# A change to a kernel

A Trainium2 kernel in raw Bass. Each change is traced through the code before it is run; then its result is given, and at the end why.

## The inputs

The reference program's inputs, by name, type and shape:

~~~text
L0_attn_hidden_states: float32 [8, 512, 128]
L0_attn_norm_w: float32 [128]
L0_attn_in_proj_w: float32 [128, 5152]
L0_attn_conv_w: float32 [3072, 4]
L0_attn_conv_b: float32 [3072]
L0_attn_dt_bias: float32 [32]
L0_attn_A_log: float32 [32]
L0_attn_D: float32 [32]
L0_attn_gate_norm_w: float32 [2048]
L0_attn_out_proj_w: float32 [2048, 128]
L0_ffn_ln1_g: float32 [128]
L0_ffn_ln1_b: float32 [128]
L0_ffn_w1: float32 [512, 128]
L0_ffn_b1: float32 [512]
L0_ffn_ln2_g: float32 [512]
L0_ffn_ln2_b: float32 [512]
L0_ffn_w2: float32 [128, 512]
L0_ffn_b2: float32 [128]
~~~

## The kernel

This version passes the check below. Parts that the changes do not touch are left out, as marked.

~~~python
from contextlib import ExitStack
import concourse.bass as bass
from concourse import mybir
F32 = mybir.dt.float32
F32R = mybir.dt.float32r
BF16 = mybir.dt.bfloat16
ALU = mybir.AluOpType
ACT = mybir.ActivationFunctionType
AX_X = mybir.AxisListType.X
P = 128
NB, S, DM = 8, 512, 128
H, HP, G, NS, KW = 32, 64, 8, 64, 4
DI = H * HP
CH = S // P
NCH = NB * CH
UNITS, R = G // 2, 4
SLOTS = UNITS * R
TILES = 10
CONVS = 6
HID = 512
HT = HID // P
EPS = 1e-5
MAGIC = 1.5 * 2.0 ** 23
Z0, X0, B0, C0, DT0 = 0, DI, 2 * DI, 2 * DI + G * NS, 2 * DI + 2 * G * NS
DPROJ = DT0 + H
PLAN = [[2, 3], [0, 1], [4], [5]]
CONV_ORDER = [(q, t) for q in range(UNITS) for r in range(R) for t in PLAN[r]]
NCONV = len(CONV_ORDER)
def tap_numbers():
    found, n = {}, 0
    for q in range(UNITS):
        for r in range(R):
            for shift in range(1, KW):
                for t in PLAN[r]:
                    found[q, t, shift] = n
                    n += 1
    return found
TAP = tap_numbers()
NTAP = len(TAP)
LAG_SSD, LAG_M, LAG_STATE, LAG_Y, LAG_SUM, LAG_VAR, LAG_FACTOR, LAG_NORM, LAG_OUT = 4, 5, 6, 7, 8, 12, 13, 14, 15
QUANT_SLOT = 7
XN_SLOT = 8
XO_SLOT = LAG_OUT
def back(b, n, lag):
    m = n - lag
    while m < 0:
        b, m = b - 1, m + SLOTS
    if isinstance(b, int) and not 0 <= b < NB:
        return None
    return b, m
def following(b):
    return None if isinstance(b, int) and b + 1 >= NB else b + 1
def misc_plan():
    plan = []
    for q in range(UNITS):
        for r in range(R):
            n = 4 * q + r
            plan.append((n, "xt", LAG_SSD, 0))
            plan.append((n, "s", LAG_STATE, 0))
            if r == 0:
                plan.append((n, "var", LAG_VAR, 0))
            if r == 1:
                plan.append((n, "bt", LAG_M, 0))
                plan += [(n, "cb", LAG_M, 0), (n, "cb", LAG_M, 1)]
                plan.append((n, "rbc", LAG_FACTOR, 0))
            if n == XO_SLOT:
                plan.append((n, "xo", SLOTS, 0))
            if n == XN_SLOT:
                plan.append((n, "xn", 0, 0))
    return plan
MISC = misc_plan()
PROJ = [(4 * q + r, t) for q in range(UNITS) for r in range(R) for t in PLAN[r] + ["z"]]
assert len(PROJ) % 2 == 0
def proj_position(n, t):
    return PROJ.index((n, t))
assert len(MISC) % 2 == 0
def build(nc, hid_in, norm_w, in_w, conv_w, conv_b, dt_bias, a_log, d_skip, gnorm_w, out_w,
          ln1_g, ln1_b, w1, b1, ln2_g, ln2_b, w2, b2, out):
    ctx = ExitStack()
    with ctx:
        def sb(name, shape, dt=F32):
            return ctx.enter_context(nc.sbuf_tensor(name, shape, dt))
        def pb(name, shape, dt=F32):
            return ctx.enter_context(nc.psum_tensor(name, shape, dt))
        def sem(name):
            return ctx.enter_context(nc.semaphore(name))
        ident4 = sb("ident4", [P, S])
        ident = ident4[:, 0:P]
        ident_b = sb("ident_b", [P, P], BF16)
        sel = sb("sel", [96, SLOTS, 2 * P], BF16)
        blockones = sb("blockones", [P, 2])
        neghalf = sb("neghalf", [P, 8])
        inv_dm = sb("inv_dm", [P, 8])
        eps_c = sb("eps_c", [P, 8])
        one_c = sb("one_c", [P, 1])
        w_hi = sb("w_hi", [P, UNITS, TILES, P], F32R)
        w_lo = sb("w_lo", [P, UNITS, TILES, P], F32R)
        wdt_hi = sb("wdt_hi", [P, H], F32R)
        wdt_lo = sb("wdt_lo", [P, H], F32R)
        w_out = sb("w_out", [P, SLOTS, DM])
        nw = sb("nw", [P, 1])
        cw = sb("cw", [P, UNITS, CONVS, KW])
        cb_bias = sb("cb_bias", [P, UNITS, CONVS])
        dskip = sb("dskip", [P, SLOTS])
        gnw = sb("gnw", [P, SLOTS])
        dtb = sb("dtb", [P, H])
        alog = sb("alog", [P, H])
        aexp = sb("aexp", [P, 2, H])
        w1t = sb("w1t", [P, HID])
        w2t = sb("w2t", [P, HID])
        fg1 = sb("fg1", [P, 1])
        fb1 = sb("fb1", [P, 1])
        fg2 = sb("fg2", [P, HT])
        fb2 = sb("fb2", [P, HT])
        dt_all = sb("dt_all", [P, NCH, H])
        da_parts = sb("da_parts", [96, NB * S], BF16)
        pr_parts = sb("pr_parts", [96, NB * S], BF16)
        xn_dram = nc.dram_tensor("xn_scratch", (P, NCH, DM), F32, kind="Internal").ap()
        res_dram = nc.dram_tensor("residual_scratch", (P, NCH, DM), F32, kind="Internal").ap()
        x1_dram = nc.dram_tensor("x1_scratch", (P, NCH, DM), F32, kind="Internal").ap()
        xn_hi = sb("xn_hi", [P, 2, S], F32R)
        xn_lo = sb("xn_lo", [P, 2, S], F32R)
        xn_stage = sb("xn_stage", [P, CH, DM])
        r_stage = sb("r_stage", [P, CH, DM])
        conv = sb("conv", [P, 4, S])
        bt = sb("bt", [P, CH, P])
        chan = sb("chan", [P, 2 * CONVS - 1, S])
        gate = sb("gate", [P, R, S])
        cbs = sb("cbs", [P, 2, S])
        lm = sb("lm", [P, 4, 2, S])
        xdt = sb("xdt", [P, 4, S])
# ... lines 132 to 144 left out
        def xn_of(ring, b):
            return ring[:, bass.ds(b % 2, 1), :].rearrange("p a s -> p (a s)")
        def chan_of(q, t):
            return 0 if t == 0 else 1 + (CONVS - 1) * (q % 2) + t - 1
# ... lines 149 to 208 left out
        gate_done = sem("gate_done")
        cb_ready = sem("cb_ready")
        cb_copied = sem("cb_copied")
        bt_ready = sem("bt_ready")
        bt_copied = sem("bt_copied")
# ... lines 214 to 219 left out
        pend_done = sem("pend_done")
        m_done = sem("m_done")
        s_ready = sem("s_ready")
        hstep = sem("hstep")
# ... lines 224 to 272 left out
        def after(eng, s, per, b, i):
            if isinstance(b, int) and b * per + i + 1 <= 0:
                return
            eng.wait_ge(s, b * per + (i + 1))
        def raw_t(i):
            return work[:, 1024 * i:1024 * i + 1024].rearrange("p (c d) -> p c d", d=DM)
        qw, qt = conv[:, 0:2, :], conv[:, 2:4, :]
        ones = xn_stage[:, 0, :]
        qs = xn_stage[:, 1, :]
        fx = cbs[:, :, :].rearrange("p a (c d) -> p a c d", d=DM)
        fres = gflat.rearrange("p (c d) -> p c d", d=DM)
        fxn = xdt[:, 0, :].rearrange("p (c d) -> p c d", d=DM)
# ... lines 285 to 298 left out
        def ffn_steps(step, loop):
            for i in range(-1, 2):
                step(i, i % 2, i // 2)
            with loop(1, NB // 2 - 1) as k:
                step(k * 2, 0, k)
                step(k * 2 + 1, 1, k)
            for i in range(NB - 2, NB + 2):
                step(i, i % 2, i // 2)
        def there(i, shift):
            return not isinstance(i, int) or 0 <= i + shift < NB
        def reach(eng, s, value, per, more=0):
            if isinstance(value, int) and value * per + more <= 0:
                return
            eng.wait_ge(s, value * per + more)
        def tile_sources(q):
            found = []
            bsrc = raw_w2[:, P * q:P * q + P]
            csrc = raw_w2[:, G * NS + P * q:G * NS + P * q + P]
            found.append((0, (bsrc, lambda w: w[:, q, 0, :])))
            found.append((1, (csrc, lambda w: w[:, q, 1, :])))
            for t0, at in ((2, X0), (CONVS, Z0)):
                src = raw_w[:, at + 512 * q:at + 512 * q + 512].rearrange("p (a r d) -> p r a d", a=2, r=R)
                found.append((t0, (src, lambda w, t0=t0: w[:, q, t0:t0 + R, :].rearrange("p r (a d) -> p r a d", a=2))))
            return found
        NSMALL = 3 + 2 * UNITS * 4 + 4 + 4
        def misc_position(kind, n, k=0):
            return [j for j, x in enumerate(MISC) if x[0] == n and x[1] == kind][k]
        def misc_of(kind, n, k=0):
            return misc_bank[misc_position(kind, n, k) % 2][:, :]
        block = ctx.enter_context(nc.Block())
# ... lines 329 to 368 left out
            def batch(b):
                if following(b) is not None:
                    sp.wait_ge(xnt_ready, b + 1)
                    sp.dma_start(xn_stage[:, :, :], xn_dram[:, bass.ds((b + 1) * CH, CH), :]).then_inc(staged, 16)
                if not (isinstance(b, int) and b == 0):
                    sp.wait_ge(x1_done, b)
                    sp.dma_start(x1_dram[:, bass.ds((b - 1) * CH, CH), :], r_stage[:, :, :]).then_inc(x1_stored, 16)
                    sp.wait_ge(x1_stored, b * 16)
                if not (isinstance(b, int) and b == NB):
                    sp.dma_start(r_stage[:, :, :], res_dram[:, bass.ds(b * CH, CH), :]).then_inc(res_loaded, 16)
# ... lines 379 to 387 left out
            def store(j):
                sp.wait_ge(f_out, j + 1)
                sp.dma_start(out_v[bass.ds(j, 1)].rearrange("b p c d -> p (b c) d"), fres[:, bass.ds(j * CH, CH), :]).then_inc(f_stored, 16)
            def step(i, par, k):
                if there(i, 1):
                    reach(sp, f_xn, i, CH)
                    sp.dma_start(fx[:, 1 - par, :, :], x1_dram[:, bass.ds((i + 1) * CH, CH), :]).then_inc(f_loaded[1 - par], 16)
                if isinstance(i, int) and i == -1:
                    sp.dma_start(bias1[:, :], b1.rearrange("(o h) -> o h", o=1).broadcast_to([P, HID])).then_inc(b_load, 16)
                if isinstance(i, int) and i == 0:
                    sp.dma_start(bias2[:, :], b2.rearrange("(o h) -> o h", o=1).broadcast_to([P, DM])).then_inc(b_load, 16)
                    sp.dma_start(fres, x1_dram).then_inc(b_load, 16)
                if there(i, -2):
                    store(i - 2)
# ... lines 402 to 404 left out
        def _(gp):
# ... lines 406 to 459 left out
            def slot(b, n):
                q, r = divmod(n, R)
                if back(b, n, LAG_NORM) is not None:
# ... lines 463 to 466 left out
                    gp.tensor_tensor(gated[:, v % 2, m % R, :], gated[:, v % 2, m % R, :], rbs[:, :], ALU.mult).then_inc(normed, 1)
                ssd = back(b, n, LAG_M)
                if ssd is not None:
                    bb, m = ssd
                    mq, mr = divmod(m, R)
                    after(gp, xdt_done, SLOTS, bb, m)
                    after(gp, scanned, 2 * SLOTS, bb, 2 * m + 1)
                    after(gp, s_ready, SLOTS, bb, m - 2)
                    for a in range(2):
                        ldec = (lm[:, mr, a, :].rearrange("p (c i) -> p c i", c=CH)[:, 0:CH - 1, P - 1:P]
                                .broadcast_to([P, CH - 1, HP]))
                        gp.tensor_tensor(xw[:, mr % 2, :, HP * a:HP * a + HP],
                                         xdt[:, mr, :].rearrange("p (c d) -> p c d", c=CH)[:, 0:CH - 1, HP * a:HP * a + HP],
                                         ldec, ALU.mult).then_inc(xw_done, 1)
                    after(gp, cb_copied, 2 * UNITS, bb, 2 * mq + 1)
                    after(gp, xw_done, 2 * SLOTS, bb, 2 * m + 1)
                    gp.tensor_tensor(lm[:, mr, :, :], lm[:, mr, :, :], cbs[:, :, :], ALU.mult).then_inc(m_done, 1)
                yy = back(b, n, LAG_SUM)
                if yy is not None and yy[1] % R > 0:
                    bb, m = yy
                    after(gp, sq_done, SLOTS, bb, m)
                    after(gp, ssum_step, 3 * UNITS, bb, 3 * (m // R) + m % R - 2)
# ... lines 489 to 522 left out
        def _(act):
# ... lines 524 to 526 left out
            act.wait_ge(w_norm, 1)
            act.activation(wdt_hi[:, :], raw_w2[:, DT0 - 4096:DT0 - 4096 + H], ACT.Copy).then_inc(w_split_dt, 1)
            act.wait_ge(w_norm, 2)
            for q in range(UNITS):
                for t0, src in tile_sources(q):
                    act.activation(src[1](w_hi), src[0], ACT.Copy).then_inc(whi, 1)
            for b in range(NB):
                act.wait_ge(xn_t, b + 1)
                if b >= 2:
                    act.wait_ge(dt_mm, b - 1)
                act.activation(xn_hi[:, b % 2, :], bank[b % 2][:, :], ACT.Copy).then_inc(xnhi, 1)
            act.wait_ge(dtstep_v, 2)
            act.activation(aexp[:, :, :], aexp[:, :, :], ACT.Exp).then_inc(dtstep_a, 1)
# ... lines 540 to 543 left out
            for i in range(NB):
                act.wait_ge(da_t, i + 1)
                act.activation(da_parts[:, S * i:S * i + S], bank[i % 2][0:96, 0:S // 2].bitcast(BF16), ACT.Copy).then_inc(da_copied, 1)
            act.wait_ge(wo_loaded, 16 * 2 * UNITS)
            act.wait_ge(small_loaded, NSMALL * 16)
            for k in range(SLOTS):
                act.activation(w_out[:, k, :], w_out[:, k, :], ACT.Copy, scale=gnw[:, k:k + 1]).then_inc(wo_scaled, 1)
            act.wait_ge(pr_split, 5)
            act.wait_ge(res_stored, 64)
            act.wait_ge(xnt_ready, 1)
            act.activation(xn_hi[:, 0, :], bank[6][:, :], ACT.Copy).then_inc(hi_done, 1)
            def slot(b, n):
                q, r = divmod(n, R)
                real = not (isinstance(b, int) and b == NB)
                if real:
                    for t in PLAN[r]:
                        ci = CONV_ORDER.index((q, t))
                        after(act, proj_ready, NCONV, b, ci)
                        after(act, silu_done, NCONV, b, ci - 4)
                        act.activation(conv[:, ci % 4, :], proj_bank[proj_position(n, t) % 2][:, :], ACT.Identity,
                                       scale=cw[:, q, t, KW - 1:KW], bias=cb_bias[:, q, t:t + 1]).then_inc(acc_init, 1)
                prev = back(b, n, 1)
                if prev is not None:
                    bb, m = prev
                    pq, prr = divmod(m, R)
                    for t in PLAN[prr]:
                        i = CONV_ORDER.index((pq, t))
                        after(act, tap, NTAP, bb, TAP[pq, t, KW - 1])
                        if t == 0:
                            after(act, bt_ready, UNITS, bb, pq - 1)
                            after(act, cb_ready, 2 * UNITS, bb, 2 * (pq - 1) + 1)
                        elif t == 1:
                            after(act, cdec_done, SLOTS, bb, 4 * (pq - 2) + 3)
                        else:
                            after(act, skipped, SLOTS, bb, 4 * (pq - 2) + t - 2)
                        act.activation(chan[:, chan_of(pq, t), :], conv[:, i % 4, :], ACT.Silu).then_inc(silu_done, 1)
                st = back(b, n, LAG_STATE + 1)
                if st is not None:
                    bb, m = st
                    after(act, hstep, 3 * SLOTS, bb, 3 * m + 2)
                    after(act, y_ready, SLOTS, bb, m - 2)
                    for a in range(2):
                        half = slice(HP * a, HP * a + HP)
                        act.activation(hbd[half, m % 2, :, half], hpk[half, m % 2, :, :], ACT.Copy).then_inc(hbd_done, 1)
                yy = back(b, n, LAG_SUM)
                if yy is not None:
                    bb, m = yy
                    after(act, gated_done, SLOTS, bb, m)
                    v = m // R
                    if m % R == 0:
                        after(act, var_ready, UNITS, bb, v - 2)
                        after(act, ssum_step, 3 * UNITS, bb, 3 * v - 1)
                        dst = ssum[:, v % 2, :]
                    else:
                        after(act, ssum_step, 3 * UNITS, bb, 3 * v + m % R - 2)
                        dst = sq[:, :]
                    act.activation(dst, gated[:, v % 2, m % R, :], ACT.Square).then_inc(sq_done, 1)
                if r == 1 and back(b, n, LAG_FACTOR) is not None:
                    bb, m = back(b, n, LAG_FACTOR)
                    v = m // R
                    after(act, rstd_done, UNITS, bb, v)
                    after(act, rbc_ready, UNITS, bb, v - 1)
                    act.activation(rexp[:, :, :], rtok[:, :].unsqueeze(2).broadcast_to([P, 2 * CH, HP]), ACT.Copy).then_inc(rexp_done, 1)
                ssd = back(b, n, LAG_SSD)
                if n == XN_SLOT and following(b) is not None:
                    after(act, xnt_ready, 1, b, 1)
                    act.activation(xn_of(xn_hi, following(b)), misc_of("xn", n), ACT.Copy).then_inc(hi_done, 1)
                if n == XO_SLOT - 1 and back(b, n, SLOTS) is not None:
                    bb, _ = back(b, n, SLOTS)
                    after(act, out_step, SLOTS, bb, SLOTS - 1)
                    after(act, xo_ready, 1, bb, -1)
                    act.activation(ocm[:, :], out_bank[:, :], ACT.Copy).then_inc(out_copied, 1)
                if r == 0 and back(b, n, LAG_VAR) is not None:
                    bb, m = back(b, n, LAG_VAR)
                    v = m // R
                    after(act, var_ready, UNITS, bb, v)
                    after(act, rstd_done, UNITS, bb, v - 1)
                    act.activation(vtok[:, :], misc_of("var", n)[:, 0:2 * CH], ACT.Identity, scale=1.0 / (DI // G),
                                   bias=eps_c[:, 0:1]).then_inc(var_copied, 1)
                if r == 1 and back(b, n, LAG_M) is not None:
                    bb, m = back(b, n, LAG_M)
                    v = m // R
                    after(act, bt_ready, UNITS, bb, v)
                    after(act, s_ready, SLOTS, bb, m - 1)
                    act.activation(bt[:, :, :], misc_of("bt", n).rearrange("p (c d) -> p c d", c=CH), ACT.Copy).then_inc(bt_copied, 1)
                    for a in range(2):
                        after(act, cb_ready, 2 * UNITS, bb, 2 * v + a)
                        after(act, m_done, SLOTS, bb, m - 1)
                        act.activation(cbs[:, a, :], misc_of("cb", n, a), ACT.Copy).then_inc(cb_copied, 1)
                if ssd is not None:
                    bb, m = ssd
                    after(act, z_ready, SLOTS, bb, m)
                    after(act, gated_done, SLOTS, bb, m - 4)
                    act.activation(gate[:, m % R, :], proj_bank[proj_position(n, "z") % 2][:, :], ACT.Silu).then_inc(gate_done, 1)
                if r == 1 and back(b, n, LAG_FACTOR) is not None:
                    bb, m = back(b, n, LAG_FACTOR)
                    v = m // R
                    after(act, rbc_ready, UNITS, bb, v)
                    after(act, normed, SLOTS, bb, 4 * v - 1)
                    act.activation(rbs[:, :], misc_of("rbc", n), ACT.Copy).then_inc(rbc_copied, 1)
            for n in range(SLOTS):
                slot(0, n)
            with act.Fori(1, NB - 1) as b:
                for n in range(SLOTS):
                    slot(b, n)
            for b in (NB - 1, NB):
                for n in range(SLOTS):
                    slot(b, n)
                    if (b, n) == (NB, QUANT_SLOT):
                        act.wait_ge(q_load, 32)
                        for k in range(2):
                            act.activation(qt[:, k, :], qw[:, k, :], ACT.Abs, accum_out=qs[:, k:k + 1]).then_inc(q_abs, 1)
            for k in range(2):
                act.wait_ge(q_t, k + 1)
                act.activation((w1t, w2t)[k][:, :], bank[k][:, :], ACT.Copy).then_inc(q_copied, 1)
            def step(i, par, k):
                if there(i, 0):
                    for c in range(CH):
                        reach(act, f_h, i, CH, c + 1)
                        reach(act, f_nt, i, HT, -HT)
                        act.activation(fge[:, par, c, :], fh[:, c, :], ACT.Gelu).then_inc(f_gelu, 1)
                if there(i, 1):
                    reach(act, f_t, i, 1, 2)
                    reach(act, f_mm1, i, CH, CH)
                    act.activation(fxt, bank[0][:, :], ACT.Identity, scale=fg1[:, :], bias=fb1[:, :]).then_inc(f_tcopy, 1)
                if there(i, -1):
                    for t in range(HT):
                        reach(act, f_nt, i, HT, t + 1 - HT)
                        reach(act, f_mm2, i, 1, -1)
                        act.activation(fnt[:, t, :], bank[3 + t % 2][:, :], ACT.Identity, scale=fg2[:, t:t + 1],
                                       bias=fb2[:, t:t + 1]).then_inc(f_ntcopy, 1)
            act.wait_ge(xo_ready, NB)
            ffn_steps(step, act.Fori)
        @block.vector
        def _(dve):
            V = nc.vector
            dve.wait_ge(x_loaded, 64)
            for i in range(4):
                V.tensor_reduce(stat[:, 8 * i:8 * i + 8], xg[i], AX_X, ALU.add).then_inc(mean_sum, 1)
            dve.wait_ge(mean_sum, 4)
            V.tensor_scalar(stat[:, 32:64], stat[:, 0:32], 1.0 / DM, None, ALU.mult).then_inc(mean_sum, 1)
            dve.wait_ge(mean_sum, 5)
            for i in range(4):
                V.tensor_tensor(xc[i], xg[i],
                                stat[:, 32 + 8 * i:40 + 8 * i].unsqueeze(2).broadcast_to([P, 8, DM]),
                                ALU.subtract).then_inc(cent, 1)
            for i in range(4):
                dve.wait_ge(sqd, i + 1)
                V.tensor_reduce(stat[:, 64 + 8 * i:72 + 8 * i], raw_t(i), AX_X, ALU.add).then_inc(sq_sum, 1)
            dve.wait_ge(w_loaded, 32)
            dve.wait_ge(small_loaded, NSMALL * 16)
            V.tensor_scalar(raw_w2, raw_w2, nw[:, :], None, ALU.mult).then_inc(w_norm, 1)
            V.tensor_scalar(raw_w, raw_w, nw[:, :], None, ALU.mult).then_inc(w_norm, 1)
            for i in range(4):
                dve.wait_ge(rr_pool, 8 * i + 8)
                V.tensor_tensor(raw_t(i), xc[i],
                                stat[:, 192 + 8 * i:200 + 8 * i].unsqueeze(2).broadcast_to([P, 8, DM]),
                                ALU.mult).then_inc(t_done, 1)
# ... lines 702 to 718 left out
            def chain(ins):
                nonlocal step
                step += 1
                ins.then_inc(dtstep_v, 1)
                dve.wait_ge(dtstep_v, step)
# ... lines 724 to 787 left out
            def slot(b, n):
                q, r = divmod(n, R)
                real = not (isinstance(b, int) and b == NB)
                ssd, state, yy = back(b, n, LAG_SSD), back(b, n, LAG_STATE), back(b, n, LAG_Y)
                def scans():
                    bb, m = ssd
                    after(dve, y_ready, SLOTS, bb, m - 4)
                    for a in range(2):
                        after(dve, bc_ready, 3 * SLOTS, bb, 3 * m + a)
                        V.tensor_tensor_scan(lm[:, m % R, a, :], bc_bank[(3 * m + a) % 2][:, :], ident4[:, :], 0.0,
                                             ALU.mult, ALU.add).then_inc(scanned, 1)
                def x_times_dt():
                    bb, m = ssd
                    mq, mr = divmod(m, R)
                    after(dve, xt_ready, SLOTS, bb, m)
                    dt_b = (dt_all[:, bass.ds(bb * CH, CH), 8 * mq + mr:8 * mq + mr + 5:4]
                            .unsqueeze(3).broadcast_to([P, CH, 2, HP]))
                    V.tensor_tensor(xdt[:, mr, :].rearrange("p (c a d) -> p c a d", c=CH, a=2),
                                    misc_of("xt", n).rearrange("p (c a d) -> p c a d", c=CH, a=2),
                                    dt_b, ALU.mult).then_inc(xdt_done, 1)
                def taps(shift):
                    for t in PLAN[r]:
                        ci, i = CONV_ORDER.index((q, t)), proj_position(n, t)
                        if shift == 1:
                            after(dve, acc_init, NCONV, b, ci)
                        else:
                            after(dve, tap, NTAP, b, TAP[q, t, shift - 1])
                        V.scalar_tensor_tensor(out=conv[:, ci % 4, shift:S], in0=proj_bank[i % 2][:, 0:S - shift],
                                               scalar=cw[:, q, t, KW - 1 - shift:KW - shift],
                                               in1=conv[:, ci % 4, shift:S], op0=ALU.mult, op1=ALU.add).then_inc(tap, 1)
                def state_step(c):
                    bb, m = state
                    sbank = misc_of("s", n)
                    if c == 0:
                        after(dve, s_ready, SLOTS, bb, m)
                        after(dve, hbd_done, 2 * SLOTS, bb, 2 * (m - 2) + 1)
                        V.tensor_copy(hpk[:, m % 2, 0, :], sbank[:, 0:NS]).then_inc(hstep, 1)
                    else:
                        after(dve, hstep, 3 * SLOTS, bb, 3 * m + c - 1)
                        V.scalar_tensor_tensor(out=hpk[:, m % 2, c, :], in0=hpk[:, m % 2, c - 1, :],
                                               scalar=pend[:, m % R, c:c + 1], in1=sbank[:, NS * c:NS * c + NS],
                                               op0=ALU.mult, op1=ALU.add).then_inc(hstep, 1)
                def chunk_products():
                    bb, m = ssd
                    after(dve, bc_ready, 3 * SLOTS, bb, 3 * m + 2)
                    V.tensor_copy(pend[:, m % R, :].unsqueeze(2),
                                  bc_bank[(3 * m + 2) % 2][:, :].rearrange("p (c i) -> p c i", c=CH)[:, :, P - 1:P]).then_inc(pend_done, 1)
                def decay_c():
                    bb, m = ssd
                    V.tensor_tensor(cdec[:, m % R, :], bc_bank[(3 * m + 2) % 2][:, :], chan[:, chan_of(m // R, 1), :],
                                    ALU.mult).then_inc(cdec_done, 1)
                def skip():
                    bb, m = yy
                    v, mr = divmod(m, R)
                    after(dve, y_ready, SLOTS, bb, m)
                    after(dve, out_step, SLOTS, bb, m - 8)
                    V.scalar_tensor_tensor(out=gated[:, v % 2, mr, :], in0=chan[:, chan_of(v, 2 + mr), :],
                                           scalar=dskip[:, m:m + 1], in1=y_bank[:, :],
                                           op0=ALU.mult, op1=ALU.add).then_inc(skipped, 1)
                def times_gate():
                    bb, m = yy
                    v, mr = divmod(m, R)
                    after(dve, gate_done, SLOTS, bb, m)
                    after(dve, skipped, SLOTS, bb, m)
                    V.tensor_tensor(gated[:, v % 2, mr, :], gated[:, v % 2, mr, :], gate[:, mr, :],
                                    ALU.mult).then_inc(gated_done, 1)
                one_tile = len(PLAN[r]) == 1
                if ssd is not None:
                    scans()
                    if not one_tile:
                        x_times_dt()
                if real:
                    taps(1)
                if ssd is not None and one_tile:
                    x_times_dt()
                if real:
                    taps(2)
                if state is not None and one_tile:
                    state_step(0)
                if real:
                    taps(3)
                if state is not None and not one_tile:
                    state_step(0)
                if ssd is not None:
                    chunk_products()
                if state is not None:
                    state_step(1)
                if ssd is not None:
                    decay_c()
                if state is not None:
                    state_step(2)
                if yy is not None:
                    skip()
                    times_gate()
                if n == XN_SLOT and following(b) is not None:
                    after(dve, hi_done, 1, b, 1)
                    V.tensor_tensor(xn_of(xn_lo, following(b)), misc_of("xn", n), xn_of(xn_hi, following(b)).bitcast(F32),
                                    ALU.subtract).then_inc(lo_done, 1)
                if n == XO_SLOT and back(b, n, SLOTS) is not None:
                    bb, _ = back(b, n, SLOTS)
                    after(dve, xo_ready, 1, bb, 0)
                    dve.wait_ge(res_loaded, bb * 16 + 16)
                    xs = r_stage[:, :, :]
                    V.tensor_tensor(xs, misc_of("xo", n).rearrange("p (c d) -> p c d", d=DM), xs, ALU.add).then_inc(x1_done, 1)
            for n in range(SLOTS):
                slot(0, n)
            with dve.Fori(1, NB - 1) as b:
                for n in range(SLOTS):
                    slot(b, n)
            def quantise():
                qn = 0
                def qchain(ins):
                    nonlocal qn
                    qn += 1
                    ins.then_inc(q_step, 1)
                    dve.wait_ge(q_step, qn)
                V.memset(ones, 1.0).then_inc(q_ones, 1)
                dve.wait_ge(q_tot, 1)
                mean, scale, inv = qs[:, 4:6], qs[:, 8:10], qs[:, 12:14]
                qchain(V.tensor_scalar(mean, bank[0][:, 0:2], 1.0 / (HID * DM), EPS, ALU.mult, ALU.max))
                qchain(V.reciprocal(scale, mean))
                qchain(V.reciprocal(inv, scale))
                for k in range(2):
                    w, t = qw[:, k, :], qt[:, k, :]
                    qchain(V.tensor_scalar(t, w, scale[:, k:k + 1], 2.0, ALU.mult, ALU.min))
                    qchain(V.tensor_scalar(t, t, -2.0, MAGIC, ALU.max, ALU.add))
                    qchain(V.tensor_scalar(t, t, MAGIC, None, ALU.subtract))
                    qchain(V.tensor_scalar(t, t, 1.0, -1.0, ALU.min, ALU.max))
                    qchain(V.scalar_tensor_tensor(out=t, in0=t, scalar=inv[:, k:k + 1], in1=w, op0=ALU.mult, op1=ALU.subtract))
                    qchain(V.tensor_tensor(w, w, t, ALU.add))
            for b in (NB - 1, NB):
                for n in range(SLOTS):
                    slot(b, n)
                    if (b, n) == (NB, QUANT_SLOT):
                        quantise()
            dve.wait_ge(xo_ready, NB)
            def step(i, par, k):
                def last_aggr(mv, bn, s):
                    V.bn_aggr(mv[:, CH - 1, :], bn[:, CH - 1, :]).then_inc(s, 1)
                if there(i, 1):
                    for c in range(CH):
                        if c == 0:
                            reach(dve, f_loaded[1 - par], k + par, 16, 16)
                            reach(dve, f_xn, i, CH, CH)
                        else:
                            reach(dve, f_xstats, i, CH, CH + c)
                        V.bn_stats(bn_x[:, c, :], fx[:, 1 - par, c, :]).then_inc(f_xstats, 1)
                        if c > 0:
                            V.bn_aggr(mv_x[:, c - 1, :], bn_x[:, c - 1, :]).then_inc(f_xaggr, 1)
                    reach(dve, f_xstats, i, CH, 2 * CH)
                    if not there(i, 0):
                        last_aggr(mv_x, bn_x, f_xaggr)
                if there(i, 0):
                    for c in range(CH):
                        reach(dve, f_mm1, i, CH, c + 1)
                        reach(dve, f_gelu, i, CH, c + 1 - CH)
# ... lines 944 to 980 left out
        def _(pe):
            MM, TR = nc.tensor.matmul, nc.tensor.transpose
            pe.wait_ge(consts, 26)
            pe.wait_ge(w_split_dt, 2)
            def dt_products(b):
                pe.wait_ge(xnlo, b + 1)
                for c in range(CH):
                    dst = bank[2 + b // 4][:, H * (CH * (b % 4) + c):H * (CH * (b % 4) + c + 1)]
                    tok = slice(P * c, P * c + P)
                    MM(dst, xn_hi[:, b % 2, tok], wdt_hi[:, :], start=True, stop=False)
                    MM(dst, xn_lo[:, b % 2, tok], wdt_hi[:, :], start=False, stop=False)
                    last = MM(dst, xn_hi[:, b % 2, tok], wdt_lo[:, :], start=False, stop=True)
                last.then_inc(dt_mm, 1)
# ... lines 994 to 1024 left out
            def misc_free(b, n, kind, k=0):
# ... lines 1026 to 1040 left out
                wb, wm = who
                if pkind == "cb":
                    after(pe, cb_copied, 2 * UNITS, wb, 2 * (wm // R) + pk)
                elif pkind == "bt":
                    after(pe, bt_copied, UNITS, wb, wm // R)
# ... lines 1046 to 1055 left out
            def proj_free(b, i):
                bb = b
                while True:
# ... lines 1059 to 1063 left out
                    pn, pt = PROJ[i]
                    who = back(bb, pn, LAG_SSD if pt == "z" else 0)
                    if who is not None:
                        break
                if pt == "z":
                    after(pe, gate_done, SLOTS, *who)
                else:
                    after(pe, tap, NTAP, bb, TAP[pn // R, pt, KW - 1])
            def transpose_xn(src, dst):
                for c in range(CH):
                    last = TR(dst[:, P * c:P * c + P], src[:, c, :], ident)
                last.then_inc(xnt_ready, 1)
            transpose_xn(xc[0], bank[6])
            def project(b, n, t, who):
                q = n // R
                i = proj_position(n, t)
                proj_free(b, i)
                bb, m = who
                out_b = proj_bank[i % 2][:, :]
                tile = (m // R, CONVS + m % R) if t == "z" else (q, t)
                wh, wl = w_hi[:, tile[0], tile[1], :], w_lo[:, tile[0], tile[1], :]
                if (q, t) == CONV_ORDER[0]:
                    after(pe, lo_done, 1, b, 0)
                hi, lo = xn_of(xn_hi, bb), xn_of(xn_lo, bb)
                MM(out_b, wh, hi, start=True, stop=False)
                MM(out_b, wh, lo, start=False, stop=False)
                MM(out_b, wl, hi, start=False, stop=True).then_inc(z_ready if t == "z" else proj_ready, 1)
            def spread(bb, m, k):
                i = 3 * m + k
                pm, pk = divmod(i - 2, 3)
                if pk < 2:
                    after(pe, scanned, 2 * SLOTS, bb, 2 * pm + pk)
                else:
                    after(pe, cdec_done, SLOTS, bb, pm)
                first = (0, P, HP)[k]
                MM(bc_bank[i % 2][:, :], sel[:, m, first:first + P], (pr_parts if k == 2 else da_parts)[:, bass.ds(bb * S, S)],
                   start=True, stop=True).then_inc(bc_ready, 1)
            def slot(b, n):
                q, r = divmod(n, R)
                real = not (isinstance(b, int) and b == NB)
                ssd = back(b, n, LAG_SSD)
                if ssd is not None:
                    bb, m = ssd
                    mq, mr = divmod(m, R)
                    after(pe, silu_done, NCONV, bb, CONV_ORDER.index((mq, 2 + mr)))
                    misc_free(b, n, "xt")
                    for c in range(CH):
                        last = TR(misc_of("xt", n)[:, P * c:P * c + P], chan[:, chan_of(mq, 2 + mr), P * c:P * c + P], ident)
                    last.then_inc(xt_ready, 1)
                if real:
                    for t in PLAN[r]:
                        project(b, n, t, (b, n))
                st = back(b, n, LAG_STATE)
                if st is not None:
                    bb, m = st
                    after(pe, xw_done, 2 * SLOTS, bb, 2 * m + 1)
                    after(pe, bt_copied, UNITS, bb, m // R)
                    misc_free(b, n, "s")
                    for a in range(2):
                        half = slice(HP * a, HP * a + HP)
                        for c in range(CH - 1):
                            last = MM(misc_of("s", n)[half, NS * c:NS * c + NS], bt[:, c, half], xw[:, m % 2, c, half],
                                      start=True, stop=True)
                    last.then_inc(s_ready, 1)
                if ssd is not None:
                    spread(*ssd, 2)
                if back(b, n, LAG_OUT) is not None:
                    bb, m = back(b, n, LAG_OUT)
                    after(pe, normed, SLOTS, bb, m)
                    if m == 0:
                        after(pe, out_copied, 1, bb, -1)
                    last = MM(out_bank[:, :], w_out[:, m, :], gated[:, (m // R) % 2, m % R, :], start=(m == 0), stop=(m == SLOTS - 1))
                    last.then_inc(out_step, 1)
                yy = back(b, n, LAG_Y)
                if yy is not None:
                    bb, m = yy
                    mr = m % R
                    after(pe, m_done, SLOTS, bb, m)
                    after(pe, hbd_done, 2 * SLOTS, bb, 2 * m + 1)
                    after(pe, cdec_done, SLOTS, bb, m)
                    after(pe, skipped, SLOTS, bb, m - 1)
                    for c in range(CH):
                        tok = slice(P * c, P * c + P)
                        if c > 0:
                            MM(y_bank[:, tok], hbd[:, m % 2, c - 1, :], cdec[:, mr, tok], start=True, stop=False)
                        for a in range(2):
                            half = slice(HP * a, HP * a + HP)
                            last = MM(y_bank[half, tok], xdt[:, mr, P * c + HP * a:P * c + HP * a + HP], lm[:, mr, a, tok],
                                      start=(c == 0), stop=True)
                    last.then_inc(y_ready, 1)
                if r == 0 and back(b, n, LAG_VAR) is not None:
                    bb, m = back(b, n, LAG_VAR)
                    v = m // R
                    after(pe, ssum_step, 3 * UNITS, bb, 3 * v + 2)
                    misc_free(b, n, "var")
                    for c in range(CH):
                        last = MM(misc_of("var", n)[:, 2 * c:2 * c + 2], ssum[:, v % 2, P * c:P * c + P], blockones[:, :], start=True, stop=True)
                    last.then_inc(var_ready, 1)
                if r == 1 and back(b, n, LAG_M) is not None:
                    bb, m = back(b, n, LAG_M)
                    v = m // R
                    misc_free(b, n, "bt")
                    for c in range(CH):
                        last = TR(misc_of("bt", n)[:, P * c:P * c + P], chan[:, 0, P * c:P * c + P], ident)
                    last.then_inc(bt_ready, 1)
                if r == 1 and back(b, n, LAG_M) is not None:
                    bb, m = back(b, n, LAG_M)
                    v = m // R
                    after(pe, silu_done, NCONV, bb, CONV_ORDER.index((v, 1)))
                    for a in range(2):
                        half = slice(HP * a, HP * a + HP)
                        misc_free(b, n, "cb", a)
                        for c in range(CH):
                            tok = slice(P * c, P * c + P)
                            last = MM(misc_of("cb", n, a)[:, tok], chan[half, 0, tok], chan[half, chan_of(v, 1), tok],
                                      start=True, stop=True)
                        last.then_inc(cb_ready, 1)
                if ssd is not None:
                    project(b, n, "z", ssd)
                if r == 1 and back(b, n, LAG_FACTOR) is not None:
                    bb, m = back(b, n, LAG_FACTOR)
                    v = m // R
                    after(pe, rexp_done, UNITS, bb, v)
                    misc_free(b, n, "rbc")
                    for c in range(CH):
                        last = TR(misc_of("rbc", n)[:, P * c:P * c + P], rexp[:, 2 * c:2 * c + 2, :].rearrange("p a d -> p (a d)"), ident)
                    last.then_inc(rbc_ready, 1)
                if n == XN_SLOT and following(b) is not None:
                    pe.wait_ge(staged, b * 16 + 16)
                    misc_free(b, n, "xn")
                    transpose_xn(xn_stage, misc_of("xn", n))
                if n == XO_SLOT and back(b, n, SLOTS) is not None:
                    bb, _ = back(b, n, SLOTS)
                    after(pe, out_copied, 1, bb, 0)
                    misc_free(b, n, "xo")
                    for c in range(CH):
                        last = TR(misc_of("xo", n)[:, P * c:P * c + P], ocm[:, P * c:P * c + P], ident)
                    last.then_inc(xo_ready, 1)
                if back(b, n + 1, LAG_SSD) is not None:
                    for k in range(2):
                        spread(*back(b, n + 1, LAG_SSD), k)
            for n in range(SLOTS):
                slot(0, n)
            with pe.Fori(1, NB - 1) as b:
                for n in range(SLOTS):
                    slot(b, n)
            for b in (NB - 1, NB):
                for n in range(SLOTS):
                    slot(b, n)
                    if (b, n) == (NB, QUANT_SLOT):
                        pe.wait_ge(q_abs, 2)
                        pe.wait_ge(q_ones, 1)
                        MM(bank[0][:, 0:2], ones, qs[:, 0:2], start=True, stop=True).then_inc(q_tot, 1)
            for k in range(2):
                pe.wait_ge(q_step, 9 + 6 * k)
                for t in range(HT):
                    last = TR(bank[k][:, P * t:P * t + P], qw[:, k, P * t:P * t + P], ident)
                last.then_inc(q_t, 1)
            pe.wait_ge(q_copied, 2)
            def step(i, par, k):
                if there(i, -2):
                    reach(pe, f_ntcopy, i, HT, -HT)
                    reach(pe, f_out, i, 1, -2)
                    for c in range(CH):
                        for t in range(HT):
                            last = MM(bank[5][:, P * c:P * c + P], fnt[:, t, P * c:P * c + P], w2t[:, P * t:P * t + P],
                                      start=(t == 0), stop=(t == HT - 1))
                    last.then_inc(f_mm2, 1)
                if there(i, 1):
                    reach(pe, f_xn, i, CH, 2 * CH)
                    reach(pe, f_tcopy, i, 1, 1)
                    for c in range(CH):
                        last = TR(bank[0][:, P * c:P * c + P], fxn[:, c, :], ident)
                    last.then_inc(f_t, 1)
                    reach(pe, f_tcopy, i, 1, 2)
                    for c in range(CH):
                        reach(pe, f_h, i, CH, c + 1)
                        MM(h_bank[c][:, :], fxt[:, P * c:P * c + P], w1t[:, :], start=True, stop=True).then_inc(f_mm1, 1)
                if there(i, -1):
                    for t in range(HT):
                        reach(pe, f_nrm, i, CH)
                        reach(pe, f_ntcopy, i, HT, t - 1 - HT)
# ... lines 1246 to 1249 left out
_INS = ["L0_attn_hidden_states", "L0_attn_norm_w", "L0_attn_in_proj_w", "L0_attn_conv_w", "L0_attn_conv_b",
# ... lines 1251 to 1253 left out
def kernel(**inputs):
# ... lines 1255 to 1259 left out
    for name in _INS:
        a = _np.ascontiguousarray(inputs[name])
        arrays[f"in_{name}"] = a
        args.append(nc.dram_tensor(f"in_{name}", a.shape, mybir.dt.from_np(a.dtype), kind="ExternalInput").ap())
    out = nc.dram_tensor("out_tokens", (NB, S, DM), F32, kind="ExternalOutput").ap()
# ... lines 1265 to 1268 left out
~~~

## The check

Each version is built for the chip and then run in the instruction-level simulator with its race detector on. The run must end, and the outputs must be finite and agree with the reference within bounds. A version can fail by a data race, a semaphore race, a deadlock, NaN or inf, wrong values, a read of memory that it has not written, or a refusal by the build. The simulator fills memory that was never written with NaN and refuses most reads of bytes that still belong to an earlier tile. The race detector takes semaphore waits and drains, with what follows from them, as order. Queue order serves between TensorE's matmuls and transposes, except in the row-tile case below; on another engine it does not order a compute instruction's write after an earlier compute instruction's read, whatever the distance. It also counts as data races, when nothing orders them, two engines on one PSUM bank and 32-partition quadrant, reads included; two matmuls from different row tiles of one tiling mode into one bank and quadrant; and two Pool instructions in which different Q7 cores both read or both write the same 16 partitions, the cores being counted from each operand's start partition. A wait on an engine's compute instruction covers its earlier compute instructions. Most reads of SBUF or PSUM bytes last written under another tensor's name are refused, padding included.

## Change 1, to the kernel above

~~~diff
--- before.py
+++ after.py
@@ -23,7 +23,7 @@
 MAGIC = 1.5 * 2.0 ** 23
 Z0, X0, B0, C0, DT0 = 0, DI, 2 * DI, 2 * DI + G * NS, 2 * DI + 2 * G * NS
 DPROJ = DT0 + H
-PLAN = [[2, 3], [0, 1], [4], [5]]
+PLAN = [[2], [3, 4], [0, 1], [5]]
 CONV_ORDER = [(q, t) for q in range(UNITS) for r in range(R) for t in PLAN[r]]
 NCONV = len(CONV_ORDER)
 def tap_numbers():
@@ -39,7 +39,7 @@
 NTAP = len(TAP)
 LAG_SSD, LAG_M, LAG_STATE, LAG_Y, LAG_SUM, LAG_VAR, LAG_FACTOR, LAG_NORM, LAG_OUT = 4, 5, 6, 7, 8, 12, 13, 14, 15
 QUANT_SLOT = 7
-XN_SLOT = 8
+XN_SLOT = 7
 XO_SLOT = LAG_OUT
 def back(b, n, lag):
     m = n - lag
@@ -59,9 +59,9 @@
             plan.append((n, "s", LAG_STATE, 0))
             if r == 0:
                 plan.append((n, "var", LAG_VAR, 0))
+                plan += [(n, "cb", LAG_SSD, 0), (n, "cb", LAG_SSD, 1)]
             if r == 1:
                 plan.append((n, "bt", LAG_M, 0))
-                plan += [(n, "cb", LAG_M, 0), (n, "cb", LAG_M, 1)]
                 plan.append((n, "rbc", LAG_FACTOR, 0))
             if n == XO_SLOT:
                 plan.append((n, "xo", SLOTS, 0))
@@ -626,15 +626,18 @@
                     after(act, bt_ready, UNITS, bb, v)
                     after(act, s_ready, SLOTS, bb, m - 1)
                     act.activation(bt[:, :, :], misc_of("bt", n).rearrange("p (c d) -> p c d", c=CH), ACT.Copy).then_inc(bt_copied, 1)
-                    for a in range(2):
-                        after(act, cb_ready, 2 * UNITS, bb, 2 * v + a)
-                        after(act, m_done, SLOTS, bb, m - 1)
-                        act.activation(cbs[:, a, :], misc_of("cb", n, a), ACT.Copy).then_inc(cb_copied, 1)
                 if ssd is not None:
                     bb, m = ssd
                     after(act, z_ready, SLOTS, bb, m)
                     after(act, gated_done, SLOTS, bb, m - 4)
                     act.activation(gate[:, m % R, :], proj_bank[proj_position(n, "z") % 2][:, :], ACT.Silu).then_inc(gate_done, 1)
+                if r == 0 and ssd is not None:
+                    bb, m = ssd
+                    v = m // R
+                    for a in range(2):
+                        after(act, cb_ready, 2 * UNITS, bb, 2 * v + a)
+                        after(act, m_done, SLOTS, bb, m - 1)
+                        act.activation(cbs[:, a, :], misc_of("cb", n, a), ACT.Copy).then_inc(cb_copied, 1)
                 if r == 1 and back(b, n, LAG_FACTOR) is not None:
                     bb, m = back(b, n, LAG_FACTOR)
                     v = m // R
@@ -874,10 +877,11 @@
                     state_step(1)
                 if ssd is not None:
                     decay_c()
+                if yy is not None:
+                    skip()
                 if state is not None:
                     state_step(2)
                 if yy is not None:
-                    skip()
                     times_gate()
                 if n == XN_SLOT and following(b) is not None:
                     after(dve, hi_done, 1, b, 1)
@@ -1125,8 +1129,6 @@
                             last = MM(misc_of("s", n)[half, NS * c:NS * c + NS], bt[:, c, half], xw[:, m % 2, c, half],
                                       start=True, stop=True)
                     last.then_inc(s_ready, 1)
-                if ssd is not None:
-                    spread(*ssd, 2)
                 if back(b, n, LAG_OUT) is not None:
                     bb, m = back(b, n, LAG_OUT)
                     after(pe, normed, SLOTS, bb, m)
@@ -1134,6 +1136,8 @@
                         after(pe, out_copied, 1, bb, -1)
                     last = MM(out_bank[:, :], w_out[:, m, :], gated[:, (m // R) % 2, m % R, :], start=(m == 0), stop=(m == SLOTS - 1))
                     last.then_inc(out_step, 1)
+                if ssd is not None:
+                    spread(*ssd, 2)
                 yy = back(b, n, LAG_Y)
                 if yy is not None:
                     bb, m = yy
@@ -1166,8 +1170,10 @@
                     for c in range(CH):
                         last = TR(misc_of("bt", n)[:, P * c:P * c + P], chan[:, 0, P * c:P * c + P], ident)
                     last.then_inc(bt_ready, 1)
-                if r == 1 and back(b, n, LAG_M) is not None:
-                    bb, m = back(b, n, LAG_M)
+                if ssd is not None:
+                    project(b, n, "z", ssd)
+                if r == 0 and ssd is not None:
+                    bb, m = ssd
                     v = m // R
                     after(pe, silu_done, NCONV, bb, CONV_ORDER.index((v, 1)))
                     for a in range(2):
@@ -1178,8 +1184,6 @@
                             last = MM(misc_of("cb", n, a)[:, tok], chan[half, 0, tok], chan[half, chan_of(v, 1), tok],
                                       start=True, stop=True)
                         last.then_inc(cb_ready, 1)
-                if ssd is not None:
-                    project(b, n, "z", ssd)
                 if r == 1 and back(b, n, LAG_FACTOR) is not None:
                     bb, m = back(b, n, LAG_FACTOR)
                     v = m // R
~~~

### Trace

1. The hunks in order.
 - `PLAN` becomes `[[2], [3, 4], [0, 1], [5]]`. It changes `CONV_ORDER`, `TAP`, `PROJ`, the conv ring and proj bank parity.
 - `XN_SLOT` goes from 8 to 7 (misc bank, `xn_hi`, `xn_lo`).
 - `MISC`: the `cb` pair moves from r == 1, `LAG_M` to r == 0, `LAG_SSD`.
 - ScalarE: the `cbs` copies move to r == 0, after the gate.
 - VectorE: `skip()` moves ahead of `state_step(2)`.
 - TensorE: `spread(*ssd, 2)` goes after the out matmul.
 - TensorE: z projection precedes `cb`, and `cb` runs at r == 0.

2. Conv ring. Per q the order is 2 | 3,4 | 0,1 | 5, so indices 0 to 5 plus 6q. ScalarE waits `silu_done` for ci-4 before `acc_init`, and in a slot the silus of the previous slot come later. Would ci-4 be a silu not yet issued?
 - r=0: 6q-4 is the previous tile 4, silu in slot 4q-2.
 - r=1: previous tiles 0 and 1, silu in slot 4q-1.
 - r=2: previous tile 5 (slot 4q) and this q's tile 2 (slot 4q+1), used in 4q+2.
 - r=3: tile 3, silu in 4q+2, used in 4q+3.
 All were issued earlier. `NCONV` is still 24, a multiple of 4, so the ring wraps cleanly. `TAP` is built from `PLAN[r]`, shift outside t, as `taps(1..3)` runs.

3. Proj banks. Per q the positions are 0:2, 1:z, 2:3, 3:4, 4:z, 5:0, 6:1, 7:z, 8:5, 9:z; total 40. The same-slot dependencies on i-2 are z at 4 on tile 3 and z at 7 on tile 0. Can VectorE finish those taps without TensorE work after z? In a two-tile slot it does `scans` (`bc_ready` from the end of the previous TensorE slot), `x_times_dt` (`xt_ready`, first in the slot), then taps needing `acc_init`, hence `proj_ready`, all ahead of z. No cycle. Part of `proj_free` is left out; the printed wait on the last tap or `gate_done` covers readers, since `tap` itself waited `acc_init`.

4. Misc order. MISC per slot is r0: xt, s, var, cb0, cb1; r1: xt, s, bt, rbc; r2, r3: xt, s; plus xn at slot 7 and xo at slot 15. That is 13·4+2 = 54, even. TensorE issues xt, s, var or bt, z, cb, rbc, xn, xo: the same order. Positions of q=0: var 2, cb0 3, cb1 4, then xt 5, s 6, bt 7, rbc 8.

5. Does cb0 at position 3 deadlock on s at position 1 of the same slot? That needs `state_step(2)`, now behind `skip()`, which waits `y_ready` of the same slot and `out_step` for m-8 (slot (n-15)+15 = n). TensorE issues out, spread 2 and y before cb, so both arrive. cb1 waits on var's copy, which ScalarE issues before its `cbs` copies. Next slot, xt 5 and s 6 wait `cb_copied`. `misc_free` is partly left out; its printed `cb` line uses `2 * (wm // R) + pk`, which fits m = 4v.

6. ScalarE `cbs` at slot 4v+4 waits `m_done` for 4v-1, done by Pool in its own slot 4v+4 (lag 5). Is that a cycle? That Pool work needs `xdt_done` and `scanned` from slot 4v+3, `s_ready` m-2 from slot 4v+3, and `cb_copied` of v-1 from slot 4v. Its own `xw_done` comes next. The preceding norm at m = 4v-10 uses the rbc of v-3, from slot 4v+1; its waits are partly left out. Nothing visible needs ScalarE's later work. At n=4, b=0 the wait value is 0 and is skipped; at b=1 it is 16, the previous batch's m=15. Pool's m=4v multiply in slot 4v+5 waits `cb_copied` 2v+1. Both directions are ordered.

7. `cb` in slot 4v+4 reads chan tiles 0 and 1. Their silus are in slot 4v+3, and TensorE waits index (v,1) = 6v+4, which covers 6v+3. `bt`, in 4v+5, has no silu wait of its own, but follows that one on TensorE. For overwrite, tile 0's silu in slot 4q+3 waits `bt_ready` q-1 (slot 4q+1) and `cb_ready` 2(q-1)+1 (slot 4q). Tile 1's follows that and waits `cdec_done` 4(q-2)+3. Tiles 2 to 5 wait `skipped`, in slots 4q-1 to 4q+2, against silus in 4q+1, 4q+2, 4q+2, 4q+4.

8. `decay_c` reads tile 1 with no silu wait, and the silu is now one slot nearer: slot 4v+3 against 4v+4. Who orders it? With a real batch, `taps(1)` in 4v+4 waits `acc_init`, which ScalarE issues after that silu; the check counts a wait on an engine's compute instruction as covering its earlier compute instructions. At (NB, 0) there are no taps: m=12, v=3, silu in (NB-1, 15). There `state_step(0)`, ahead of `decay_c` in a one-tile slot, handles m=10 and waits `hbd_done` 2·8+1. That hbd copy is ScalarE work in slot 8+7 = 15, placed after the silu block. The tail is covered too.

9. XN at slot 7. The buffer of parity (b+1)%2 was last read by z projections of batch b-1, the last at slot 3. ScalarE's write waits `xnt_ready` from TensorE slot 7, later than slot 3; `xn_lo` waits `hi_done`. ScalarE reaches this copy before its gate in slot 7, so does TensorE's z before xn need that gate? z is position 9 in the q-group and waits z at 7, the gate of slot 6. No cycle. Misc position 26 waits the xt at 24, and `CONV_ORDER[0]` still triggers the `lo_done` wait, at tile 2.

10. Moved VectorE and TensorE pieces. `times_gate` waits `skipped`; `state_step(2)` waits `hstep`. `spread` 2 waits `scanned` 2m; out ahead of it waits `normed` for n-15, from Pool slot n-1, which needs nothing from VectorE slot n. The next-slot spread k=1 waits `cdec_done` m, ahead of `skip`.

11. Row tiles: cb0 and cb1 use chan halves, hence different row tiles. The Trainium skill's PSUM page warns of two row tiles writing one bank; adjacent misc positions put them in different banks, and reuse waits for the copies. No new operand or allocation appears.

12. No fault was found. The riskiest access is `decay_c` reading tile 1 at (NB, 0), closed by `after(dve, hbd_done, 2 * SLOTS, bb, 2 * (m - 2) + 1)`. What remains is risk in the left-out Pool and `misc_free` lines. The forecast is a pass.

Verdict before the run: it passes the check (chance of passing: 86 in 100).

### Result

The version passed the check.

## Why change 1 passed

A near version deadlocked:

~~~text
DeadlockException: Deadlock detected!
simulate(): machine quiescent with 19 timeline(s) still parked — deadlock:
  Core 0: ACT waits for PE, PE waits for ACT.
  The program has branches, so an instruction said to be still to come may never run.
  Core 0: ACT is stuck at I-1489 (Activation, kernel.py:610): xnt_ready (Sem132) is 1 and must be >= 2. PE I-6200 (Matmult, kernel.py:1078) would add 1, but comes 3 instructions after I-6197, where PE is stuck; 1 more instruction would add to it.
  Core 0: PE is stuck at I-6197 (Matmult, kernel.py:1078): cb_copied (Sem145) is 
~~~

From that version to this one:

~~~diff
--- before.py
+++ after.py
@@ -40,5 +40,5 @@
 LAG_SSD, LAG_M, LAG_STATE, LAG_Y, LAG_SUM, LAG_VAR, LAG_FACTOR, LAG_NORM, LAG_OUT = 4, 5, 6, 7, 8, 12, 13, 14, 15
 QUANT_SLOT = 7
-XN_SLOT = 8
+XN_SLOT = 7
 XO_SLOT = LAG_OUT
 def back(b, n, lag):
@@ -609,11 +609,4 @@
                     after(act, xnt_ready, 1, b, 1)
                     act.activation(xn_of(xn_hi, following(b)), misc_of("xn", n), ACT.Copy).then_inc(hi_done, 1)
-                if r == 0 and ssd is not None:
-                    bb, m = ssd
-                    v = m // R
-                    for a in range(2):
-                        after(act, cb_ready, 2 * UNITS, bb, 2 * v + a)
-                        after(act, m_done, SLOTS, bb, m - 1)
-                        act.activation(cbs[:, a, :], misc_of("cb", n, a), ACT.Copy).then_inc(cb_copied, 1)
                 if n == XO_SLOT - 1 and back(b, n, SLOTS) is not None:
                     bb, _ = back(b, n, SLOTS)
@@ -639,4 +632,11 @@
                     after(act, gated_done, SLOTS, bb, m - 4)
                     act.activation(gate[:, m % R, :], proj_bank[proj_position(n, "z") % 2][:, :], ACT.Silu).then_inc(gate_done, 1)
+                if r == 0 and ssd is not None:
+                    bb, m = ssd
+                    v = m // R
+                    for a in range(2):
+                        after(act, cb_ready, 2 * UNITS, bb, 2 * v + a)
+                        after(act, m_done, SLOTS, bb, m - 1)
+                        act.activation(cbs[:, a, :], misc_of("cb", n, a), ACT.Copy).then_inc(cb_copied, 1)
                 if r == 1 and back(b, n, LAG_FACTOR) is not None:
                     bb, m = back(b, n, LAG_FACTOR)
~~~

The easiest place to break was the one-slot coupling between the `xn` copy and the `cbs` copies on ScalarE. In the near version `XN_SLOT` is 8, an r == 0 slot, so `xn` stands in `MISC` at position 31, after cb0 at 29 and cb1 at 30. It shares cb0's bank, so TensorE must wait for `cb_copied` before transposing. ScalarE issued the `xn` copy, behind `after(act, xnt_ready, 1, b, 1)`, ahead of the `cbs` copies. At b = 0 that is the printed "xnt_ready (Sem132) is 1 and must be >= 2", with TensorE stuck on `cb_copied`: a closed cycle.

`XN_SLOT = 7` removes it. `xn` is now at position 26, and 24 is slot 7's `xt`, read by VectorE before it needs `xn`. Moving the `cbs` copies alone, with slot 8 kept, would leave them behind the `xn` copy (not run).

The move of those copies matters separately. In slot 12, cb1 (bank of `var`) likely waits `var_copied`; the near version placed the `var` copy after the `cbs` copies, which would close a second cycle (not run; that `misc_free` line is left out). The rule comes from the code: in-order queues plus two alternating misc banks.

On a chip. No chip run of this version is shown, and a pass in the simulator leaves that open.

The trace in hindsight. The forecast was right. Step 9 decided it: "Misc position 26 waits the xt at 24" is the fact that the near version lacks, and step 5 covers the other cycle: "cb1 waits on var's copy, which ScalarE issues before its `cbs` copies". Step 12 names `decay_c` as the riskiest access, while the near run shows the misc order to be the fragile one. Steps 3, 5, 6 and 10 lean in part on left-out `proj_free`, `misc_free` or Pool lines; the pass settles those doubts for the simulator.

To carry over. When a change moves a user of a two-bank rotation to another slot, list the new position order and check that each engine's queue frees position i-2 before it waits for position i.
